# A change to a kernel

A Trainium2 kernel in raw Bass. Each change is traced through the code before it is run; then its result is given, and at the end why.

## The kernel

This version passes the check below. Parts that the changes do not touch are left out, as marked.

~~~python
from contextlib import ExitStack
import concourse.bass as bass
from concourse import mybir
F32 = mybir.dt.float32
F32R = mybir.dt.float32r
ALU = mybir.AluOpType
ACT = mybir.ActivationFunctionType
AX_X = mybir.AxisListType.X
P = 128
D = 512
KC = D // P
DK = 32
HC = P // DK
NCH = D // P
HALF = 2 * HC
KP = 3 * DK
PAIR = 2 * NCH
EPS = 1e-5
LAG_SPLIT = -5
LAG_LOAD_X = -6
LAG_SCORE = 3
LAG_PV = 4
LAG_OUT = 8
LAG_NORM = 9
# ... lines 25 to 33 stand in the diff
    def back(self, lag):
        return Slot(self.u, self.k - lag)
    def over(self, d, plus=0, times=1):
        return self.u * (PAIR // d * times) + (self.k // d + plus) * times
    def valid(self, n):
        return not isinstance(self.u, int) or 0 <= PAIR * self.u + self.k < n
    def is_first(self):
        return isinstance(self.u, int) and PAIR * self.u + self.k == 0
def at_least(engine, sem, value):
    if not isinstance(value, int) or value > 0:
        engine.wait_ge(sem, value)
def all_at_least(engine, *waits):
    for _, value in waits:
        if not isinstance(value, int):
            engine.compute_val(value)
# ... lines 49 to 67 stand in the diff
    CX = 3
    xt, xh, xl, y, wvh, wvl, bv_row = (keep[n] for n in ("xt", "xh", "xl", "y", "wvh", "wvl", "bv_row"))
    xt_in, xh_ready, xl_ready, v_stored, v_summed, v_out = (
        keep[n] for n in ("xt_in", "xh_ready", "xl_ready", "v_stored", "v_summed", "v_out"))
    with ExitStack() as ctx:
        def sb(name, shape, dt):
            return ctx.enter_context(nc.sbuf_tensor(name, shape, dt))
        def sem(name):
            return ctx.enter_context(nc.semaphore(name))
        cx = sb("cx", [P, CX, NK], F32)
        cx1 = [sb(n, [P, KC, N1], F32R) for n in ("cx1h", "cx1l")]
        cx2 = keep["cx2"]
        w_raw = [sb(f"w_raw{i}", [P, KC, D], F32) for i in range(2)]
        wkh, wkl = sb("wkh", [P, KC, D], F32R), sb("wkl", [P, KC, D], F32R)
        kth, ktl = sb("kth", [P, 2, NK], F32R), sb("ktl", [P, 2, NK], F32R)
        bk_col = sb("bk_col", [P, KC], F32)
        pk = [ctx.enter_context(nc.psum_tensor(f"pk{i}", [P, D], F32)) for i in range(PK)]
        pv = [ctx.enter_context(nc.psum_tensor(f"pvv{i}", [P, D], F32)) for i in range(2)]
        wk_in, cx_in = ([sem(f"{n}_in{i}") for i in range(KC)] for n in ("wk", "cx"))
        biases_in, wv_in, wq_in = (sem(n) for n in ("biases_in", "wv_in", "wq_in"))
        kv_high, kv_low, q_high, q_low = (sem(n) for n in ("kv_high", "kv_low", "wq_high", "wq_low"))
        k_summed, k_high_out, k_low_out = sem("k_summed"), sem("k_high_out"), sem("k_low_out")
        k_stored = [sem(f"k_stored{i}") for i in range(2)]
        sel_ready = sem("sel_ready")
# ... lines 92 to 98 stand in the diff
            @block.sync
            def _(sp):
                def load_xt(n):
                    if n >= 2:
                        sp.wait_ge(xh_ready, n - 1)
                        sp.wait_ge(xl_ready, n - 1)
                    sp.dma_start(xt[:, n % 2, :], a["x_t"][0, P * n:P * (n + 1), :]).then_inc(xt_in[n % 2], 16)
                def by_chunk(w):
                    return w.rearrange("(c p) n -> p c n", p=P)
                for kc in range(KC):
                    sp.dma_start(w_raw[0][:, kc, :], a["Wk"][P * kc:P * (kc + 1), :]).then_inc(wk_in[kc], 16)
                    if kc >= CX:
                        sp.wait_ge(kv_high, 3 * (kc - CX) + 3)
                        sp.wait_ge(kv_low, 3 * (kc - CX) + 3)
                    sp.dma_start(cx[:, kc % CX, :], a["ctx_t"][P * kc:P * (kc + 1), :]).then_inc(cx_in[kc], 16)
                sp.dma_start(bk_col[:], a["bk"]).then_inc(biases_in, 16)
                sp.dma_start(keep["bq_col"][:], a["bq"]).then_inc(keep["bq_in"], 16)
                sp.dma_start(bv_row[:], a["bv"].partition_broadcast(P)).then_inc(biases_in, 16)
# ... lines 117 to 132 left out
                sp.wait_ge(keep["kb0_zeroed"], 1)
                src = kh_dram.rearrange("(c j d) (b k) -> b j d c k", j=HC, d=DK, k=S2)[0]
                for j in range(HC):
                    sp.dma_start(keep["kb0"][DK * j:DK * (j + 1), :, S2 * j:S2 * (j + 1)].bitcast(F32),
                                 src[j]).then_inc(keep["kb_in"][0], 16)
                for i, (r, n) in enumerate(tiles_v):
                    sp.wait_ge(v_out, i + 1)
                    sp.dma_start(v_dram[r:r + n, :], y[0:n, i % 4, :]).then_inc(v_stored[i % 4], 16)
            @block.scalar
            def _(act):
                def high(part, signal):
                    raw, hi, _ = part
                    nc.scalar.copy(hi, raw).then_inc(signal, 1)
                def k_high(i):
                    c, lo, hi = tiles_k[i]
# ... lines 148 to 150 left out
                    nc.scalar.activation(kth[:, c % 2, lo:hi], pk[i % PK][:, 0:hi - lo], ACT.Identity,
                                         bias=bk_col[:, c:c + 1]).then_inc(k_high_out, 1)
                def x_high(n):
                    act.wait_ge(xt_in[n % 2], 16 * (n // 2 + 1))
                    nc.scalar.copy(xh[:, 0, n, :], xt[:, n % 2, :]).then_inc(xh_ready, 1)
                for kc in range(KC):
                    act.wait_ge(wk_in[kc], 16)
                    high(first[3 * kc], kv_high)
                    act.wait_ge(cx_in[kc], 16)
                    high(first[3 * kc + 1], kv_high)
                    high(first[3 * kc + 2], kv_high)
                act.wait_ge(biases_in, 32)
                for i in range(PK):
                    k_high(i)
                act.wait_ge(wv_in, 16)
                for kc in range(KC):
                    high(first[3 * KC + kc], kv_high)
# ... lines 168 to 170 left out
                for i in range(PK, 2 * PK):
                    k_high(i)
                    if i - PK < KC:
                        high(second[i - PK], q_high)
# ... lines 175 to 177 left out
            def _(dve):
                def low(i):
                    raw, hi, lo = first[i]
                    dve.wait_ge(kv_high, i + 1)
                    nc.vector.tensor_tensor(lo, raw, hi.bitcast(F32), ALU.subtract).then_inc(kv_low, 1)
                def k_low(i):
                    c, lo, hi = tiles_k[i]
# ... lines 185 to 187 left out
                    nc.vector.scalar_tensor_tensor(
                        out=ktl[:, c % 2, lo:hi], in0=pk[i % PK][:, 0:hi - lo], scalar=bk_col[:, c:c + 1],
                        in1=kth[:, c % 2, lo:hi].bitcast(F32), op0=ALU.add, op1=ALU.subtract).then_inc(k_low_out, 1)
# ... lines 191 to 193 left out
                for i in range(PK):
# ... lines 195 to 197 left out
                for i in range(PK, 2 * PK):
                    k_low(i)
                for i, (r, n) in enumerate(tiles_v):
                    dve.wait_ge(v_summed, i + 1)
                    if i >= 4:
                        dve.wait_ge(v_stored[i % 4], 16 * (i // 4))
                    nc.vector.tensor_tensor(y[0:n, i % 4, :], pv[i % 2][0:n, :], bv_row[0:n, :],
                                            ALU.add).then_inc(v_out, 1)
            @block.gpsimd
            def _(pool):
                nc.gpsimd.memset(keep["kb0"][:].bitcast(F32), 0.0).then_inc(keep["kb0_zeroed"], 1)
                nc.gpsimd.memset(keep["minus_half"][:], -0.5)
                sel = keep["sel"]
# ... lines 211 to 220 left out
                x_low(1)
                for i, (raw, hi, lo) in enumerate(second):
                    pool.wait_ge(q_high, i + 1)
                    nc.gpsimd.tensor_tensor(lo, raw, hi.bitcast(F32), ALU.subtract).then_inc(q_low, 1)
                x_low(2)
                x_low(3)
            @block.tensor
# ... lines 228 to 237 stand in the diff
                for kc in range(KC):
                    for i in range(PK):
                        if i < 2:
                            pe.wait_ge(kv_low, 3 * kc + 2 + i)
                        k_products(i, kc)
                for i in range(PK, 2 * PK):
                    pe.wait_ge(k_low_out, i - PK + 1)
                    for kc in range(KC):
                        k_products(i, kc)
                pe.wait_ge(kv_low, 4 * KC)
# ... lines 248 to 254 stand in the diff
    NM = B * QT
    NS = NM - QT
    assert QT == NCH and B % 2 == 0
    SCALE = float(DK) ** -0.5
    QI = 3 * DK
    KR = QI + 1
    QB = S // DK
    wqh, wql, woh, wol, bq_col = (keep[n] for n in ("wqh", "wql", "woh", "wol", "bq_col"))
    xt, xh, xl, y, sel, minus_half, bv_row = (
        keep[n] for n in ("xt", "xh", "xl", "y", "sel", "minus_half", "bv_row"))
    ch, cl = keep["ch"], keep["cl"]
    xt_in, xh_ready, xl_ready, v_stored, v_summed, v_out = (
# ... lines 267 to 273 stand in the diff
    with ExitStack() as ctx:
        def sb(name, shape, dt):
            return ctx.enter_context(nc.sbuf_tensor(name, shape, dt))
        def psum(name):
            return ctx.enter_context(nc.psum_tensor(name, [P, 512], F32))
        def sem(name):
            return ctx.enter_context(nc.semaphore(name))
        qh, ql = (sb(n, [P, 2, 2, S], F32R) for n in ("qh", "ql"))
        z = sb("z", [P, 2, HC, 2, S], F32R)
        ks = sb("ks", [P, 2, NCH * HC, S2], F32R)
        kb = [keep["kb0"], sb("kb1", [P, NCH, HC * S2], F32R)]
        vb = sb("vb", [P, 2, D], F32)
        nm, nmt = sb("nm", [P, QT, DK], F32), sb("nmt", [P, 2, QT, DK], F32)
        prob = sb("prob", [P, HC, S], F32)
# ... lines 288 to 298 stand in the diff
        p_s = [psum(f"p_s{i}") for i in range(2)]
        p_a = [psum(f"p_a{i}") for i in range(2)]
        xn_in = [sem(f"xn_in{i}") for i in range(2)]
        kb_in = keep["kb_in"]
        ks_in = [sem(f"ks_in{i}") for i in range(2)]
        vb_in = [sem(f"vb_in{i}") for i in range(2)]
        wo_in = [sem(f"wo_in{i}") for i in range(2)]
# ... lines 306 to 312 left out
        wo_high, qh_ready, prob_ready, ch_ready, normed = (
            sem(n) for n in ("wo_high", "qh_ready", "prob_ready", "ch_ready", "normed"))
        max_turned, part_ready, rec_ready = (sem(n) for n in ("max_turned", "part_ready", "rec_ready"))
        squared, const_pool = sem("squared"), sem("const_pool")
        ql_ready, max_ready, rden_ready, cx_ready, y_ready, stats_ready = (
            sem(n) for n in ("ql_ready", "max_ready", "rden_ready", "cx_ready", "y_ready", "stats_ready"))
        mv_ready, ve_ready, nmr_ready, const_dve, y_last_scaled, y_last_done, nmean_ready, rows_tail = (
            sem(n) for n in ("mv_ready", "ve_ready", "nmr_ready", "const_dve", "y_last_scaled", "y_last_done", "nmean_ready", "rows_tail"))
        xb_ready, rstd_ready, scaled, y_done, cl_ready, kb1_zeroed, xb_last_ready, wo_low = (
            sem(n) for n in ("xb_ready", "rstd_ready", "scaled", "y_done", "cl_ready", "kb1_zeroed",
# ... lines 323 to 327 left out
        x_last = [xt[:, 0, :], xt[:, 1, :], bv_row[:], vb[:, B % 2, :]]
        def rows(m):
            if isinstance(m.u, int) and PAIR * m.u + m.k >= NS:
                return x_last[m.k % QT]
            return y[:, m.k % 4, :]
        def last_batch_chunk(g, lag):
            if isinstance(g.u, int) and 0 <= PAIR * g.u + g.k - lag - (NG - NCH) < NCH:
                return PAIR * g.u + g.k - lag - (NG - NCH)
            return None
        def last_tile(n):
            if isinstance(n.u, int) and 0 <= PAIR * n.u + n.k - NG < QT:
                return PAIR * n.u + n.k - NG
            return None
# ... lines 341 to 353 stand in the diff
                for k in range(PAIR):
                    slot(Slot(u, k))
            with engine.Fori(loop_from, loop_to) as u:
                for k in range(PAIR):
                    slot(Slot(u, k))
            for k in range(PAIR * loop_to, end):
                slot(Slot(k // PAIR, k % PAIR))
        kh_dram, kl_dram = (k.rearrange("d (b k) -> b d k", k=S2) for k in (kh_dram, kl_dram))
        block = ctx.enter_context(nc.Block())
        @block.sync
        def _(sp):
            def load_kb(b):
# ... lines 366 to 368 left out
                for j in range(HC):
                    sp.dma_start(kb[i][DK * j:DK * (j + 1), :, S2 * j:S2 * (j + 1)].bitcast(F32),
                                 src.rearrange("(c j d) k -> j d c k", j=HC, d=DK)[j]).then_inc(kb_in[i], 16)
            def load_ks(b):
                i = b.k // NCH % 2
                all_at_least(sp, (s_summed, b.over(NCH, -1, NCH * HC)))
                for part, src in enumerate((kh_dram, kl_dram, kh_dram)):
                    sp.dma_start(ks[DK * part:DK * (part + 1), i, :, :].bitcast(F32),
# ... lines 377 to 384 stand in the diff
                sp.dma_start(vb[0:S2, i, :], v_dram[b.over(NCH)]).then_inc(vb_in[i], 16)
            def load_xt(n):
                all_at_least(sp, (xh_ready, n.over(1, -1)), (xl_ready, n.over(1, -1)))
                sp.dma_start(xt[:, n.k % 2, :], xt_dram[n.over(1)]).then_inc(xt_in[n.k % 2], 16)
            for n in range(KC, -LAG_LOAD_X):
                load_xt(Slot(0, n))
            def load_wo(kc):
# ... lines 392 to 403 left out
            def load_z(part, i, src):
                for j in range(HC):
                    sp.dma_start(z[DK * part:DK * (part + 1), i, j, :, :].bitcast(F32),
                                 src[DK * j:DK * (j + 1), i, :, :].bitcast(F32)).then_inc(z_in[i], 16)
            def slot(g):
                if g.k % 2 == 0 and g.back(2).valid(NG):
                    load_maxima(g.back(2))
                if g.k % NCH == 0 and g.valid(NG):
                    load_ks(g)
                if g.k % NCH == 2 and g.valid(NG):
                    load_v(g.back(2))
                if g.k % NCH == 1 and g.back(1 - NCH).valid(NG):
                    if g.back(1).is_first():
                        sp.wait_ge(kb1_zeroed, 1)
                    load_kb(g.back(1 - NCH))
                if g.k % 2 == 1 and g.back(1).valid(NG):
                    c = g.back(1)
                    i = c.k // 2 % 2
                    all_at_least(sp, (qh_ready, c.over(1, 2)), (s_summed, c.over(2, -1, HALF)))
                    for part in range(2):
                        load_z(part, i, qh)
                    all_at_least(sp, (ql_ready, c.over(1, 2)))
                    load_z(2, i, ql)
                if g.back(LAG_STORE).valid(NS):
                    store(g.back(LAG_STORE))
                if g.back(WO_SLOTS[0] + 1).is_first():
# ... lines 430 to 441 left out
            for n, t in enumerate((2, 3, 1)):
# ... lines 443 to 447 left out
        def _(pe):
            def project_q(g, kc):
                i, c = g.k // NCH % 2, g.k % NCH
                if kc == 0:
# ... lines 452 to 454 left out
                    at_least(pe, ql_ready, g.over(1))
                for n, (w, x) in enumerate(((wqh, xh), (wqh, xl), (wql, xh))):
                    last = nc.tensor.matmul(p_q[:], w[:, kc, P * c:P * (c + 1)], x[:, i, kc, :],
                                            start=(kc == 0 and n == 0), stop=(kc == KC - 1 and n == 2))
                if kc == KC - 1:
                    last.then_inc(q_summed, 1)
            def rowmax_scores(g, t):
                if t == 0:
                    pe.wait_ge(qh_ready, g.over(1, 1))
                    if g.k % NCH == 0:
                        pe.wait_ge(kb_in[g.k // NCH % 2], g.over(PAIR, 1, 16 * KB_DMAS))
                if t < 2:
                    at_least(pe, max_ready, g.over(1, -1, QT) + t + 3)
                else:
                    pe.wait_ge(max_ready, g.over(1, 0, QT) + t - 1)
                nc.tensor.matmul(p_a[t % 2][:, 0:HC * S2], qh[:, g.k // 2 % 2, g.k % 2, P * t:P * (t + 1)],
                                 kb[g.k // NCH % 2][:, g.k % NCH, :], start=True, stop=True).then_inc(a_summed, 1)
            def scores(g, j):
                i, h = g.k // 2 % 2, HC * (g.k % NCH) + j
                if j == 0:
                    if g.is_first():
                        pe.wait_ge(const_pool, 1)
                    pe.wait_ge(z_in[i], g.over(4, 1, 16 * Z_DMAS))
                    pe.wait_ge(mx_in[i], g.over(4, 1, 16 * MX_DMAS))
                    if g.k % NCH == 0:
                        pe.wait_ge(ks_in[g.k // NCH % 2], g.over(PAIR, 1, 16 * KS_DMAS))
                at_least(pe, prob_ready, g.over(1, 0, HC) + j - 1)
                nc.tensor.matmul(p_s[j % 2][0:S2, :], ks[0:KR, g.k // NCH % 2, h, :], z[0:KR, i, j, g.k % 2, :],
                                 start=True, stop=True).then_inc(s_summed, 1)
            def values(g):
# ... lines 485 to 492 stand in the diff
                    nc.tensor.matmul(p_v[DK * j:DK * (j + 1), :], vb[0:S2, g.k // NCH % 2, DK * h:DK * (h + 1)],
                                     prob[0:S2, j, :], start=True, stop=True)
            def sums(g):
                pe.wait_ge(part_ready, g.over(1, 1))
                at_least(pe, rec_ready, g.over(1))
                for j in range(HC):
                    last = nc.tensor.matmul(p_den[DK * j:DK * (j + 1), 0:QB], sel[:], part[:, QB * j:QB * (j + 1)],
                                            start=True, stop=True)
                last.then_inc(pv_summed, 1)
            def project_out(m, kc):
# ... lines 503 to 508 stand in the diff
                        pe.wait_ge(ch_ready, m.over(QT, 1, KC))
                        pe.wait_ge(cl_ready, m.over(QT, 1, KC))
                    at_least(pe, y_ready, m.over(1))
                for n, (x, w) in enumerate(((ch, woh), (ch, wol), (cl, woh))):
                    last = nc.tensor.matmul(p_o[:], x[:, i, kc, P * t:P * (t + 1)], w[:, kc, :],
                                            start=(kc == 0 and n == 0), stop=(kc == KC - 1 and n == 2))
                if kc == KC - 1:
                    last.then_inc(o_summed, 1)
            def project_last(c):
                pe.wait_ge(ch_ready, NG - NCH + c + 1)
                pe.wait_ge(cl_ready, NG - NCH + c + 1)
                steps = [(t, c) for t in range(QT - 1)]
                if c >= NCH - 2:
                    steps += [(QT - 1, kc) for kc in (range(NCH - 1) if c == NCH - 2 else (c,))]
                for t, kc in steps:
                    bank, left, count = last_banks[t]
                    if kc == 0:
                        pe.wait_ge(left, count)
                    for n, (x, w) in enumerate(((ch, woh), (ch, wol), (cl, woh))):
                        last = nc.tensor.matmul(bank[:], x[:, (B - 1) % 2, kc, P * t:P * (t + 1)], w[:, kc, :],
# ... lines 529 to 546 stand in the diff
                if s.valid(NG):
                    scores(s, 0)
                    scores(s, 1)
                if not g.valid(NG):
                    values(v)
                for kc in range(KC):
                    if kc == 2 and not g.valid(NG):
# ... lines 554 to 567 stand in the diff
            run(pe, slot)
            project_last(NCH - 1)
        @block.scalar
        def _(act):
            def exp(g, j):
                act.wait_ge(s_summed, g.over(1, 0, HC) + j + 1)
                if j == 0:
                    if g.is_first():
                        act.wait_ge(const_pool, 2)
                    at_least(act, pv_summed, g.over(1))
                    at_least(act, part_ready, g.over(1))
                nc.scalar.activation(prob[0:S2, j, :], p_s[j % 2][0:S2, :], ACT.Exp, scale=SCALE).then_inc(prob_ready, 1)
            def split_x_high(n):
                i = n.k // KC % 2
                act.wait_ge(xt_in[n.k % 2], n.over(2, 1, 16))
                if n.k % KC == 0:
                    at_least(act, q_summed, n.over(KC, -1, NCH))
                nc.scalar.copy(xh[:, i, n.k % KC, :], xt[:, n.k % 2, :]).then_inc(xh_ready, 1)
            def q_high(g):
                i = g.k // 2 % 2
                act.wait_ge(q_summed, g.over(1, 1))
                at_least(act, a_summed, g.over(1, -3, QT))
                if g.k % 2 == 0:
                    at_least(act, z_in[i], g.over(4, 0, 16 * Z_DMAS))
                nc.scalar.activation(qh[:, i, g.k % 2, :], p_q[:], ACT.Identity,
                                     bias=bq_col[:, g.k % NCH:g.k % NCH + 1]).then_inc(qh_ready, 1)
# ... lines 594 to 604 stand in the diff
                nc.scalar.activation(xn[:, m.k % 2, :], y[:, i, :], ACT.Square, bias=ysum[:, i, :], scale=-float(D),
                                     accum_out=ssd[:, i, :]).then_inc(squared, 1)
            def load_residual(m):
                if m.is_first():
                    act.wait_ge(wo_low, KC)
                    act.wait_ge(wo_high, KC)
                all_at_least(act, (squared, m.over(1, -1)))
                act.dma_start(xn[:, m.k % 2, :], x_dram[m.over(1)]).then_inc(xn_in[m.k % 2], 16)
# ... lines 613 to 623 left out
                i = m.k % 4
                act.wait_ge(nmr_ready, m.over(1, 1))
                nc.scalar.activation(rows(m), rows(m), ACT.Identity, bias=nmr[:, i, :],
                                     scale=rstd[:, i, :]).then_inc(normed, 1)
            def store_v(i):
                r, n = tiles_v[i]
                act.wait_ge(v_out, i + 1)
                act.dma_start(v_dram.rearrange("b k d -> (b k) d")[r:r + n, :],
# ... lines 632 to 638 stand in the diff
                s, v, m, n = g.back(LAG_SCORE), g.back(LAG_PV), g.back(LAG_NORM), g.back(LAG_SPLIT)
                if g.valid(NG):
                    q_high(g)
                if s.valid(NG):
                    exp(s, 0)
                    exp(s, 1)
                if m.valid(NS):
                    square(m)
                if g.back(LAG_NORM - 2).valid(NS):
                    load_residual(g.back(LAG_NORM - 2))
# ... lines 649 to 653 left out
                if g.back(LAG_NORMALIZE).valid(NS):
                    normalize(g.back(LAG_NORMALIZE))
                if g.is_first():
                    split_x_high(Slot(0, KC))
                if n.valid(NG):
                    split_x_high(n)
                if g.back(LAG_LOAD_X).valid(NG):
                    load_xt(g.back(LAG_LOAD_X))
                t = last_tile(g.back(LAG_LOAD_X))
                if t is not None and t < QT - 1:
                    load_last(t)
                if last_tile(g.back(-1)) == 0:
# ... lines 666 to 674 stand in the diff
            def square_last(t):
                act.wait_ge(y_ready, NS + t + 1)
                act.wait_ge(ve_ready, NS - 4 + t + 1)
                nc.scalar.activation(xn[:, t % 2, :], x_last[t], ACT.Square, bias=ysum[:, t, :], scale=-float(D),
                                     accum_out=ssd[:, t, :]).then_inc(squared, 1)
            def normalize_last(t):
                act.wait_ge(nmr_ready, NS - 2 + t + 1)
# ... lines 682 to 684 left out
            nc.scalar.copy(gamma_tail[:], gamma[:]).then_inc(rows_tail, 1)
# ... lines 686 to 688 left out
            nc.scalar.copy(beta_tail[:], beta[:]).then_inc(rows_tail, 1)
# ... lines 690 to 697 left out
        @block.vector
        def _(dve):
            nc.vector.memset(nm[:], 0.0).then_inc(const_dve, 1)
            dve.wait_ge(const_dve, 1)
            dve.wait_ge(keep["bq_in"], 16)
            def add_residual(m):
                i = m.k % 4
                dve.wait_ge(o_summed, m.over(1, 1))
                dve.wait_ge(xb_ready, m.over(1, 1))
                at_least(dve, stored[i], m.over(4, 0, 16))
                nc.vector.scalar_tensor_tensor(out=y[:, i, :], in0=p_o[:], scalar=0.0, in1=xn[:, m.k % 2, :],
                                               op0=ALU.add, op1=ALU.add,
                                               accum_out=ysum[:, i, :]).then_inc(y_ready, 1)
            def sum_keys(g):
                dve.wait_ge(prob_ready, g.over(1, 1, HC))
                at_least(dve, pv_summed, g.over(1))
                nc.vector.tensor_reduce(part[:], prob[0:KP, :, :].rearrange("p h (i r) -> p (h i) r", r=DK),
                                        AX_X, ALU.add, apply_transpose=True).then_inc(part_ready, 1)
            def invert_sums(g):
                dve.wait_ge(pv_summed, g.over(1, 1))
                at_least(dve, rden_ready, g.over(1))
                nc.vector.reciprocal(rec[:], p_den[:, 0:QB]).then_inc(rec_ready, 1)
                dve.wait_ge(rec_ready, g.over(1, 1))
                at_least(dve, cx_ready, g.over(1))
                nc.vector.transpose(rden[:].rearrange("p (i r) -> p i r", r=DK),
                                    rec[:].unsqueeze(2).broadcast_to([P, QB, DK])).then_inc(rden_ready, 1)
            def variance_of_squares(m):
                i = m.k % 4
                dve.wait_ge(squared, m.over(1, 1))
                nc.vector.tensor_scalar(ve[:, i, :], ssd[:, i, :], 1.0 / D ** 3, EPS, ALU.mult, ALU.add).then_inc(ve_ready, 1)
            def minus_mean_over_std(m):
                i = m.k % 4
                dve.wait_ge(rstd_ready, m.over(1, 1))
                nc.vector.tensor_scalar(nmr[:, i, :], ysum[:, i, :], rstd[:, i, :], -1.0 / D, ALU.mult,
                                        ALU.mult).then_inc(nmr_ready, 1)
# ... lines 733 to 741 stand in the diff
                if g.k % 2 == 0:
                    at_least(dve, z_in[i], g.over(4, 0, 16 * Z_DMAS))
                nc.vector.scalar_tensor_tensor(
                    out=ql[:, i, g.k % 2, :], in0=p_q[:], scalar=bq_col[:, g.k % NCH:g.k % NCH + 1],
                    in1=qh[:, i, g.k % 2, :].bitcast(F32), op0=ALU.add, op1=ALU.subtract).then_inc(ql_ready, 1)
            def row_maxima(g, t):
                dve.wait_ge(a_summed, g.over(1, 0, QT) + t + 1)
                if t == 0 and g.k % 2 == 0:
                    at_least(dve, max_turned, g.over(2))
                nc.vector.tensor_reduce(nm[:, t, g.k % 2:HALF:2],
                                        p_a[t % 2][:, 0:HC * S2].rearrange("p (h k) -> p h k", k=S2),
                                        AX_X, ALU.max, negate=True).then_inc(max_ready, 1)
            def add_bv(i):
# ... lines 755 to 761 stand in the diff
                dve.wait_ge(max_ready, g.over(1, 1, QT))
                at_least(dve, mx_in[i], g.over(4, 0, 16 * MX_DMAS))
                nc.vector.transpose(nmt[:, i, :, :], nm[:]).then_inc(max_turned, 1)
            def slot(g):
                v, m = g.back(LAG_PV), g.back(LAG_NORM)
                if m.valid(NS) and not g.valid(NG):
                    add_residual(m)
                if v.valid(NG):
# ... lines 770 to 775 stand in the diff
                    q_low(g)
                if v.valid(NG):
                    invert_sums(v)
# ... lines 779 to 794 stand in the diff
                dve.wait_ge(xb_last_ready, t + 1)
                dve.wait_ge(squared, NS - 4 + t + 1)
                nc.vector.scalar_tensor_tensor(out=x_last[t], in0=last_banks[t][0][:], scalar=0.0, in1=x_last[t],
                                               op0=ALU.add, op1=ALU.add, accum_out=ysum[:, t, :]).then_inc(y_ready, 1)
            def minus_mean(m, n):
                dve.wait_ge(y_ready, m + 1)
                nc.vector.tensor_scalar(nmean[:, m % 4, :], ysum[:, m % 4, :], -1.0 / D, None,
                                        ALU.mult).then_inc(nmean_ready, 1)
                dve.wait_ge(nmean_ready, n + 1)
            def center_scale(m, n):
# ... lines 805 to 807 left out
                nc.vector.scalar_tensor_tensor(out=rows(Slot(0, m)), in0=rows(Slot(0, m)), scalar=nmean[:, m % 4, :],
                                               in1=gamma_tail[:], op0=ALU.add, op1=ALU.mult).then_inc(y_last_scaled, 1)
            def divide_shift(m, n):
# ... lines 811 to 813 left out
                nc.vector.scalar_tensor_tensor(out=rows(Slot(0, m)), in0=rows(Slot(0, m)), scalar=rstd[:, m % 4, :],
                                               in1=beta_tail[:], op0=ALU.mult, op1=ALU.add).then_inc(y_last_done, 1)
# ... lines 816 to 846 left out
        def _(pool):
# ... lines 848 to 861 left out
                nc.gpsimd.tensor_tensor(rstd[:, i, :], ve[:, i, :], minus_half[:], ALU.pow).then_inc(rstd_ready, 1)
            def scale(m):
                pool.wait_ge(normed, m.over(1, 1))
                nc.gpsimd.tensor_tensor(rows(m), rows(m), gamma[:], ALU.mult).then_inc(scaled, 1)
            def shift(m):
                pool.wait_ge(scaled, m.over(1, 1))
                nc.gpsimd.tensor_tensor(rows(m), rows(m), beta[:], ALU.add).then_inc(y_done, 1)
# ... lines 869 to 875 stand in the diff
                    pool.wait_ge(rows_in, 48)
                pool.wait_ge(xn_in[m.k % 2], m.over(2, 1, 16))
                nc.gpsimd.tensor_tensor(xn[:, m.k % 2, :], xn[:, m.k % 2, :], bo[:], ALU.add).then_inc(xb_ready, 1)
            def add_bo_last(t):
                pool.wait_ge(x_last_in[t], 16)
                nc.gpsimd.tensor_tensor(x_last[t], x_last[t], bo[:], ALU.add).then_inc(xb_last_ready, 1)
            def slot(g):
                v, m, n, b = g.back(LAG_PV), g.back(LAG_NORM), g.back(LAG_SPLIT), g.back(LAG_NORM - 1)
                if g.back(LAG_SCALE).valid(NS):
                    scale(g.back(LAG_SCALE))
                    shift(g.back(LAG_SCALE))
# ... lines 887 to 892 left out
                if g.is_first():
# ... lines 894 to 896 left out
                t = last_tile(g.back(LAG_SPLIT + 1))
# ... lines 898 to 901 left out
                for kc in wo_in_slot(g):
                    pool.wait_ge(wo_high, kc + 1)
                    nc.gpsimd.tensor_tensor(keep["wol"][:, kc, :], xn[:, kc % 2, :],
                                            keep["woh"][:, kc, :].bitcast(F32), ALU.subtract).then_inc(wo_low, 1)
            run(pool, slot, NG + LAG_PV - 1)
            def scale_last(t):
                pool.wait_ge(normed, NS - 2 + t + 1)
                nc.gpsimd.tensor_tensor(x_last[t], x_last[t], gamma[:], ALU.mult).then_inc(scaled, 1)
# ... lines 910 to 928 left out
            nc.gpsimd.tensor_tensor(x_last[0], x_last[0], beta[:], ALU.add).then_inc(y_done, 1)
            inverse_std_last(3)
            scale_last(1)
def xattn(nc, a, out):
    B, S, _ = a["x"].shape
    S2 = a["ctx_t"].shape[1] // B
    kh_dram = nc.dram_tensor("k_high", (D, B * S2), F32, kind="Internal").ap()
# ... lines 936 to 942 stand in the diff
                             ("xl", [P, 2, KC, S], F32R),
                             ("y", [P, 4, D], F32),
                             ("kb0", [P, NCH, HC * S2], F32R),
# ... lines 946 to 958 stand in the diff
            keep[n] = [ctx.enter_context(nc.semaphore(f"{n}{i}")) for i in range(count)]
        project_context(nc, a, keep, kh_dram, kl_dram, v_dram.rearrange("b k d -> (b k) d"), B, S2)
        attend(nc, a, keep, kh_dram, kl_dram, v_dram, out, B, S, S2)
def kernel(**inputs):
    import numpy as np
    import concourse.bacc as bacc
    from concourse.bass_utils import run_bass_kernel_spmd
    x = np.ascontiguousarray(inputs["x"])
    context = np.asarray(inputs["ctx_1024"])
    w = {n: np.asarray(inputs[f"L0_xattn_{n}"])
         for n in ("Wq", "bq", "Wk", "bk", "Wv", "bv", "Wo", "bo", "ln_gamma", "ln_beta")}
    arrays = {"x": x, "x_t": np.ascontiguousarray(x.transpose(0, 2, 1)),
# ... lines 971 to 977 stand in the diff
    xattn(nc, a, out)
    r = run_bass_kernel_spmd(nc, [{f"in_{n}": v for n, v in arrays.items()}], core_ids=[0])
    return r.results[0]["out_0_dram"]
~~~

## The check

Each version is built for the chip and then run in the instruction-level simulator with its race detector on. The run must end, and the outputs must be finite and agree with the reference within bounds. A version can fail by a data race, a semaphore race, a deadlock, NaN or inf, wrong values, a read of memory that it has not written, or a refusal by the build. The simulator fills memory that was never written with NaN and refuses most reads of bytes that still belong to an earlier tile. The race detector takes semaphore waits and drains, with what follows from them, as order. Queue order serves between TensorE's matmuls and transposes, except in the row-tile case below; on another engine it does not order a compute instruction's write after an earlier compute instruction's read, whatever the distance. It also counts as data races, when nothing orders them, two engines on one PSUM bank and 32-partition quadrant, reads included; two matmuls from different row tiles of one tiling mode into one bank and quadrant; and two Pool instructions in which different Q7 cores both read or both write the same 16 partitions, the cores being counted from each operand's start partition. A wait on an engine's compute instruction covers its earlier compute instructions. Most reads of SBUF or PSUM bytes last written under another tensor's name are refused, padding included.

## Change 1, to the kernel above

~~~diff
--- before.py
+++ after.py
@@ -25,9 +25,10 @@
 LAG_NORMALIZE = 10
 LAG_SCALE = 11
 LAG_STORE = 11
-WO_SLOTS = (3, 5)
-V_FIRST = 4
-V_SLOTS = (0, 0, 1, 1, 2, 2)
+WO_SLOTS = (1, 3)
+ROWS_SLOT = 5
+V_FIRST = 2
+V_LATE = 8
 class Slot:
     def __init__(self, u, k):
         self.u, self.k = u, k
@@ -49,19 +50,21 @@
     for sem, value in waits:
         at_least(engine, sem, value)
 def v_tiles(B, S2):
-    return [(r, min(P, B * S2 - r)) for r in range(0, B * S2, P)]
-def v_products(nc, keep, bank, parts, r, m):
-    (cxh, cxl), wvh, wvl = parts, keep["wvh"], keep["wvl"]
-    for kc in range(KC):
-        for n, (x, w) in enumerate(((cxh, wvh), (cxh, wvl), (cxl, wvh))):
-            last = nc.tensor.matmul(bank[0:m, :], x[:, kc, r:r + m], w[:, kc, :],
-                                    start=(kc == 0 and n == 0), stop=(kc == KC - 1 and n == 2))
+    first = V_FIRST * P
+    width = (B * S2 - first) // V_LATE
+    assert width <= P and first + V_LATE * width == B * S2
+    return [(P * i, P) for i in range(V_FIRST)] + [(first + width * k, width) for k in range(V_LATE)]
+def v_products(nc, keep, bank, cxh, cxl, kc, m):
+    wvh, wvl = keep["wvh"], keep["wvl"]
+    for n, (x, w) in enumerate(((cxh, wvh), (cxh, wvl), (cxl, wvh))):
+        last = nc.tensor.matmul(bank[0:m, :], x, w[:, kc, :],
+                                start=(kc == 0 and n == 0), stop=(kc == KC - 1 and n == 2))
     return last
 def project_context(nc, a, keep, kh_dram, kl_dram, v_dram, B, S2):
     NK = B * S2
     NT = 3
     N1 = V_FIRST * P
-    cuts = [0, N1, N1 + (NK - N1) // 4 * 2, NK]
+    cuts = [0, N1, (N1 + NK) // 2, NK]
     tiles_k = [(c, cuts[i], cuts[i + 1]) for c in range(KC) for i in range(NT)]
     tiles_v = v_tiles(B, S2)[:V_FIRST]
     PK = 2 * NT
@@ -92,7 +95,7 @@
         first = [part for kc in range(KC) for part in (
             (w_raw[0][:, kc, :], wkh[:, kc, :], wkl[:, kc, :]),
             (cx[:, kc % CX, 0:N1], cx1[0][:, kc, :], cx1[1][:, kc, :]),
-            (cx[:, kc % CX, N1:NK], cx2[0][:, kc, :], cx2[1][:, kc, :]))]
+            (cx[:, kc % CX, N1:NK].rearrange("p (k n) -> p k n", k=V_LATE), cx2[0][:, :, kc, :], cx2[1][:, :, kc, :]))]
         first += [(w_raw[1][:, kc, :], wvh[:, kc, :], wvl[:, kc, :]) for kc in range(KC)]
         second = [(w_raw[0][:, kc, :], keep["wqh"][:, kc, :], keep["wql"][:, kc, :]) for kc in range(KC)]
         with nc.Block() as block:
@@ -228,10 +231,16 @@
             def _(pe):
                 def k_products(i, kc):
                     c, lo, hi = tiles_k[i]
-                    (cxh, cxl), at = (cx1, lo) if hi <= N1 else (cx2, lo - N1)
+                    bank = pk[i % PK][:, 0:hi - lo]
+                    if hi <= N1:
+                        cxh, cxl = (t[:, kc, :] for t in cx1)
+                    else:
+                        half = V_LATE // 2
+                        k = half * (lo > N1)
+                        cxh, cxl = (t[:, k:k + half, kc, :] for t in cx2)
+                        bank = bank.rearrange("p (k n) -> p k n", k=half)
                     for n, (w, x) in enumerate(((wkh, cxh), (wkh, cxl), (wkl, cxh))):
-                        last = nc.tensor.matmul(pk[i % PK][:, 0:hi - lo], w[:, kc, P * c:P * (c + 1)],
-                                                x[:, kc, at:at + hi - lo],
+                        last = nc.tensor.matmul(bank, w[:, kc, P * c:P * (c + 1)], x,
                                                 start=(kc == 0 and n == 0), stop=(kc == KC - 1 and n == 2))
                     if kc == KC - 1:
                         last.then_inc(k_summed, 1)
@@ -248,7 +257,10 @@
                 for i, (r, m) in enumerate(tiles_v):
                     if i >= 2:
                         pe.wait_ge(v_out, i - 1)
-                    v_products(nc, keep, pv[i % 2], cx1, r, m).then_inc(v_summed, 1)
+                    for kc in range(KC):
+                        cxh, cxl = (t[:, kc, r:r + m] for t in cx1)
+                        last = v_products(nc, keep, pv[i % 2], cxh, cxl, kc, m)
+                    last.then_inc(v_summed, 1)
 def attend(nc, a, keep, kh_dram, kl_dram, v_dram, out, B, S, S2):
     NG = B * NCH
     QT = S // P
@@ -267,7 +279,6 @@
         keep[n] for n in ("xt_in", "xh_ready", "xl_ready", "v_stored", "v_summed", "v_out"))
     tiles_v = v_tiles(B, S2)
     VT = len(tiles_v)
-    assert VT <= V_FIRST + len(V_SLOTS) and max(V_SLOTS) < LAG_PV
     xt_dram = a["x_t"].rearrange("b (c p) s -> (b c) p s", p=P)
     x_dram = a["x"].rearrange("b (t p) d -> (b t) p d", p=P)
     out_dram = out.rearrange("b (t p) d -> (b t) p d", p=P)
@@ -288,11 +299,9 @@
         part = sb("part", [KP, HC * QB], F32)
         rec = sb("rec", [P, QB], F32)
         rden = sb("rden", [P, S], F32)
-        cx = sb("cxt", [P, 2, S], F32)
+        cx = sb("cxt", [P, S], F32)
         xn = sb("xn", [P, 2, D], F32)
         gamma, beta, bo = (sb(n, [P, D], F32) for n in ("gamma_row", "beta_row", "bo_row"))
-        stats = sb("stats", [P, 4, 6], F32)
-        mv = sb("mv", [P, 4, 2], F32)
         ve, rstd, nmr = (sb(n, [P, 4, 1], F32) for n in ("ve", "rstd", "nmr"))
         ysum, ssd, nmean = (sb(n, [P, 4, 1], F32) for n in ("ysum", "ssd", "nmean"))
         p_q, p_v, p_den, p_o = (psum(n) for n in ("p_q", "p_v", "p_den", "p_o"))
@@ -341,13 +350,12 @@
         def v_in_slot(g):
             if not isinstance(g.u, int):
                 return []
-            return [V_FIRST + n for n, k in enumerate(V_SLOTS[:VT - V_FIRST]) if k == PAIR * g.u + g.k]
+            return [V_FIRST + n for n in range(V_LATE) if n == PAIR * g.u + g.k]
         def wo_in_slot(g):
             for half in range(2):
                 if g.back(WO_SLOTS[half]).is_first():
                     return [2 * half, 2 * half + 1]
             return []
-        p_vp = [p_o, p_v]
         def run(engine, slot, end=NG + LAG_PV):
             loop_from, loop_to = 2, NG // PAIR - 1
             for u in range(loop_from):
@@ -377,8 +385,8 @@
                                  src[b.over(NCH)].rearrange("(h d) k -> d h k", d=DK)).then_inc(ks_in[i], 16)
             def load_v(b):
                 i = b.k // NCH % 2
-                if isinstance(b.u, int) and b.u == 0:
-                    tiles = range(-(-S2 // P) if b.is_first() else VT)
+                if isinstance(b.u, int) and PAIR * b.u + b.k <= 2 * NCH:
+                    tiles = range(VT if b.u else -(-S2 * (b.k // NCH + 1) // P))
                     for j in range(min(4, len(tiles))):
                         sp.wait_ge(v_stored[j], 16 * len(tiles[j::4]))
                 all_at_least(sp, (pv_summed, b.over(NCH, -1, NCH)))
@@ -485,8 +493,6 @@
                 pe.wait_ge(prob_ready, g.over(1, 1, HC))
                 if g.k % NCH == 0:
                     pe.wait_ge(vb_in[g.k // NCH % 2], g.over(PAIR, 1, 16))
-                if g.is_first():
-                    pe.wait_ge(v_out, VT)
                 at_least(pe, cx_ready, g.over(1))
                 for j in range(HC):
                     h = HC * (g.k % NCH) + j
@@ -503,6 +509,7 @@
                 i, t = m.k // QT % 2, m.k % QT
                 if kc == 0:
                     if m.is_first():
+                        pe.wait_ge(v_out, VT)
                         pe.wait_ge(wo_high, KC)
                         pe.wait_ge(wo_low, KC)
                     if t == 0:
@@ -529,18 +536,19 @@
                                                 start=(kc == 0 and n == 0), stop=(kc == KC - 1 and n == 2))
                     if kc == KC - 1:
                         last.then_inc(o_summed, 1)
-            def project_v(i):
-                pe.wait_ge(v_out, i - 1)
-                r, n = tiles_v[i]
-                v_products(nc, keep, p_vp[i % 2], keep["cx2"], r - V_FIRST * P, n).then_inc(v_summed, 1)
+            def project_v(i, kc):
+                if kc == 0:
+                    pe.wait_ge(v_out, i)
+                m = tiles_v[i][1]
+                cxh, cxl = (t[:, i - V_FIRST, kc, :] for t in keep["cx2"])
+                last = v_products(nc, keep, p_o, cxh, cxl, kc, m)
+                if kc == KC - 1:
+                    last.then_inc(v_summed, 1)
             def slot(g):
                 s, v, o = g.back(LAG_SCORE), g.back(LAG_PV), g.back(LAG_OUT)
                 if g.valid(NG):
                     for kc in range(KC):
                         project_q(g, kc)
-                tiles = v_in_slot(g)
-                if tiles:
-                    project_v(tiles[0])
                 if v.valid(NG) and g.valid(NG):
                     values(v)
                     sums(v)
@@ -554,14 +562,14 @@
                         sums(v)
                     if o.valid(NS):
                         project_out(o, kc)
+                    for i in v_in_slot(g):
+                        project_v(i, kc)
                     if s.valid(NG) and g.valid(NG) and kc in (1, 2):
                         scores(s, kc + 1)
                     if s.valid(NG) and not g.valid(NG) and kc in (2, 3):
                         scores(s, kc)
                     if g.valid(NG):
                         rowmax_scores(g, kc)
-                    if tiles and kc == 1:
-                        project_v(tiles[1])
                 c = last_batch_chunk(g, LAG_PV + 1)
                 if c is not None:
                     project_last(c)
@@ -594,11 +602,11 @@
             def ctx_high(g):
                 i = g.k // NCH % 2
                 act.wait_ge(cx_ready, g.over(1, 1))
-                if g.is_first():
-                    act.wait_ge(v_summed, VT)
+                if isinstance(g.u, int) and PAIR * g.u + g.k < V_LATE:
+                    act.wait_ge(v_summed, V_FIRST + PAIR * g.u + g.k + 1)
                 if g.k % NCH == 0:
                     at_least(act, o_summed, g.over(NCH, -1, QT))
-                nc.scalar.copy(ch[:, i, g.k % NCH, :], cx[:, g.k % 2, :]).then_inc(ch_ready, 1)
+                nc.scalar.copy(ch[:, i, g.k % NCH, :], cx[:]).then_inc(ch_ready, 1)
             def square(m):
                 i = m.k % 4
                 act.wait_ge(y_ready, m.over(1, 1))
@@ -632,7 +640,6 @@
                              y[0:n, i % 4, :]).then_inc(v_stored[i % 4], 16)
             def split_wo_high(kc):
                 act.wait_ge(wo_in[kc % 2], 16 * (kc // 2 + 1))
-                act.wait_ge(v_summed, VT)
                 nc.scalar.copy(keep["woh"][:, kc, :], xn[:, kc % 2, :]).then_inc(wo_high, 1)
             act.wait_ge(keep["bq_in"], 16)
             def slot(g):
@@ -666,9 +673,9 @@
                     load_last(QT - 1)
                 for kc in wo_in_slot(g):
                     split_wo_high(kc)
-                for i in v_in_slot(g):
+                for i in v_in_slot(g.back(1)):
                     store_v(i)
-                if g.back(WO_SLOTS[0]).is_first():
+                if g.back(ROWS_SLOT).is_first():
                     for row, src in ((gamma, "ln_gamma"), (beta, "ln_beta"), (bo, "bo")):
                         act.dma_start(row[:], a[src].partition_broadcast(P)).then_inc(rows_in, 16)
             run(act, slot, NG + LAG_PV - 1)
@@ -733,9 +740,9 @@
             def divide(g):
                 i = g.k % 2
                 dve.wait_ge(rden_ready, g.over(1, 1))
-                at_least(dve, ch_ready, g.over(1, -1))
-                at_least(dve, cl_ready, g.over(1, -1))
-                nc.vector.tensor_tensor(cx[:, i, :], p_v[:], rden[:], ALU.mult).then_inc(cx_ready, 1)
+                at_least(dve, ch_ready, g.over(1))
+                at_least(dve, cl_ready, g.over(1))
+                nc.vector.tensor_tensor(cx[:], p_v[:], rden[:], ALU.mult).then_inc(cx_ready, 1)
             def q_low(g):
                 i = g.k // 2 % 2
                 dve.wait_ge(qh_ready, g.over(1, 1))
@@ -755,7 +762,7 @@
                 dve.wait_ge(v_summed, i + 1)
                 dve.wait_ge(v_stored[i % 4], 16 * (i // 4))
                 n = tiles_v[i][1]
-                nc.vector.tensor_tensor(y[0:n, i % 4, :], p_vp[i % 2][0:n, :], bv_row[0:n, :],
+                nc.vector.tensor_tensor(y[0:n, i % 4, :], p_o[0:n, :], bv_row[0:n, :],
                                         ALU.add).then_inc(v_out, 1)
             def turn_maxima(g):
                 i = g.k // 2 % 2
@@ -770,6 +777,8 @@
                     sum_keys(v)
                 if g.back(LAG_NORMALIZE).valid(NS):
                     minus_mean_over_std(g.back(LAG_NORMALIZE))
+                for i in v_in_slot(g.back(1)):
+                    add_bv(i)
                 if m.valid(NS) and g.valid(NG):
                     add_residual(m)
                 if g.valid(NG):
@@ -779,16 +788,11 @@
                     divide(v)
                 if m.valid(NS):
                     variance_of_squares(m)
-                tiles = v_in_slot(g)
                 if g.valid(NG):
                     for t in range(QT):
                         row_maxima(g, t)
-                        if tiles and t == 1:
-                            add_bv(tiles[0])
                     if g.k % 2 == 1:
                         turn_maxima(g)
-                if tiles:
-                    add_bv(tiles[1])
             run(dve, slot, NG + LAG_PV - 1)
             def add_last(t):
                 dve.wait_ge(o_summed, NS + t + 1)
@@ -869,7 +873,7 @@
             def ctx_low(g):
                 i = g.k // NCH % 2
                 pool.wait_ge(ch_ready, g.over(1, 1))
-                nc.gpsimd.tensor_tensor(cl[:, i, g.k % NCH, :], cx[:, g.k % 2, :],
+                nc.gpsimd.tensor_tensor(cl[:, i, g.k % NCH, :], cx[:],
                                         ch[:, i, g.k % NCH, :].bitcast(F32), ALU.subtract).then_inc(cl_ready, 1)
             def add_bo(m):
                 if m.is_first():
@@ -936,7 +940,7 @@
     kl_dram = nc.dram_tensor("k_low", (D, B * S2), F32, kind="Internal").ap()
     v_dram = nc.dram_tensor("v_all", (B, S2, D), F32, kind="Internal").ap()
     with ExitStack() as ctx:
-        keep = {n: ctx.enter_context(nc.sbuf_tensor(n, [P, KC, D], F32R)) for n in ("wqh", "wql", "woh", "wol")}
+        keep = {n: ctx.enter_context(nc.sbuf_tensor(n, [P, KC, D], F32R)) for n in ("wqh", "wql", "wvh", "wvl", "woh", "wol")}
         for n, shape, dt in (("bq_col", [P, KC], F32),
                              ("xt", [P, 2, S], F32),
                              ("xh", [P, 2, KC, S], F32R),
@@ -946,13 +950,13 @@
                              ("bv_row", [P, D], F32),
                              ("sel", [KP, DK], F32), ("minus_half", [P, 1], F32)):
             keep[n] = ctx.enter_context(nc.sbuf_tensor(n, shape, dt))
-        keep["wvh"], keep["wvl"] = keep["woh"], keep["wol"]
         n2, part = B * S2 - V_FIRST * P, 2 * KC * S
-        assert n2 <= 2 * S
+        assert KC * n2 <= part
         for n in ("ch", "cl"):
             buffer = ctx.enter_context(nc.sbuf_tensor(n, [P, part], F32R))
             keep[n] = buffer[:].rearrange("p (b c s) -> p b c s", b=2, c=KC)
-            keep.setdefault("cx2", []).append(buffer[:, 0:KC * n2].rearrange("p (c n) -> p c n", c=KC))
+            late = buffer[:, part - KC * n2:part]
+            keep.setdefault("cx2", []).append(late.rearrange("p (k c n) -> p k c n", k=V_LATE, c=KC))
         for n in ("bq_in", "xh_ready", "xl_ready", "kb0_zeroed", "v_summed", "v_out"):
             keep[n] = ctx.enter_context(nc.semaphore(n))
         for n, count in (("xt_in", 2), ("v_stored", 4), ("kb_in", 2)):
@@ -971,7 +975,7 @@
               "ctx_t": np.ascontiguousarray(context.reshape(-1, D).T)}
     for n, v in w.items():
         arrays[n] = np.ascontiguousarray(v.reshape(KC, P).T if n in ("bq", "bk") else v)
-    nc = bacc.Bacc("TRN2", target_bir_lowering=False, num_devices=1)
+    nc = bacc.Bacc("TRN2", target_bir_lowering=False, num_devices=1, dynamic_dma_scratch_size=2048)
     a = {n: nc.dram_tensor(f"in_{n}", v.shape, mybir.dt.from_np(v.dtype), kind="ExternalInput").ap()
          for n, v in arrays.items()}
     out = nc.dram_tensor("out_0_dram", x.shape, F32, kind="ExternalOutput").ap()
~~~

### Trace

1. Hunks in order.
- Constants: WO_SLOTS (1,3), ROWS_SLOT 5, V_FIRST 2, V_LATE 8.
- v_tiles and v_products: new tile shapes, and one kc per call.
- cuts, `first`, k_products: cx2 becomes [P, 8, KC, width].
- Context v loop: kc moved outside v_products.
- attend: assert dropped; cxt single-buffered; stats and mv dropped; p_vp dropped.
- v_in_slot: one tile in each of slots 0..7.
- load_v: different v_stored waits.
- values loses its v_out wait; project_out gains it.
- project_v: uses bank p_o, spread over kc.
- ctx_high: per-chunk v_summed wait. split_wo_high loses its v_summed wait.
- store_v and add_bv: one slot later than the product.
- divide, ctx_low: single cx.
- keep: separate wvh/wvl, cx2 at the tail of ch/cl. DMA scratch 2048.

2. Sizes. D = S = 512, KC = HC = NCH = QT = 4, PAIR = 8. The old assert permits NK up to 1536. The literal shape is not printed; B = 16, S2 = 77 fits every printed constant (NK = 1232, old VT = 10 = 4+6). Then first = 256, width = 976/8 = 122, and 256+8·122 = 1232, so the assert holds. VT = 10. cuts = 0, 256, 744, 1232; the last two tiles are 488 wide, or 4·122, inside one 512-word bank. `lo > N1` gives k = 0 or 4. Moving operand [P,4,122] matches the output view.

3. Is ch overwritten before late tiles are read? late starts at 4096−3904 = 192, and chunk k covers 192+488k to 192+488(k+1). ctx_high(g) writes 512g to 512(g+1) after v_summed reaches g+3, meaning chunks 0..g have been multiplied. 512(g+1) ≤ 192+488(g+1) holds for g+1 ≤ 8, with equality at 8. ctx_low follows through `pool.wait_ge(ch_ready, g.over(1, 1))`. Both views carry the buffer's own name, so the name rule is respected.

4. Space, in bytes per partition. keep: six weights 49152, xt 4096, xh and xl 32768, y 8192, kb0 4928, bv_row 2048, ch and cl 32768, small 148; total 134100. attend adds qh/ql 16384, z 32768, ks 9856, kb1 4928, vb 4096, nm/nmt 1536, prob 8192, part/rec 320, rden 2048, cxt 2048, xn 4096, rows 6144, small 96; total 92512. The sum is 226612 against 229376−2048 = 227328 if the scratch argument is taken from the 224 KiB. The old sum was 212404 against about 208 KiB, so the new margin is larger by 128 bytes. Tail rows are allocated in unseen lines or alias others, equally in both versions. The context phase adds 75472 to keep, or 209572, which fits.

5. p_o reuse. project_v(i, 0) has `pe.wait_ge(v_out, i)`: tiles 0..i−1 have been evacuated. PE slot g waits for g+2, given by DVE add_bv(g+1) in its slot g, whose v_summed came from PE slot g−1. Ahead of it on DVE is only sum_keys(g−4), whose probabilities are from slot g−1. There is no cycle. project_out(0), slot 8, waits v_out ≥ 10, reached by add_bv(9) in DVE slot 8. The bank is never shared by two open groups.

6. Single cx. divide(g) waits ch_ready and cl_ready ≥ g, so both readers of chunk g−1 are finished. Their slots are partly left out, but each needs only cx_ready of the prior chunk.

7. Does v in DRAM arrive before load_v? Batch 0, SP slot 2: ceil(77/128) = 1 tile, v_stored[0] ≥ 16. Batch 1, slot 6: rows up to 154, tiles 0 and 1, both sems ≥ 16. Batch 2, slot 10 (u=1, k=0, 8 ≤ 8): all tiles, thresholds 48, 48, 32, 32. Later batches follow on SP. Reads are covered. add_bv(i) waits for the preceding store on its semaphore, so partial increments do not mix. For i = 2, 3 that wait is for 0, which passes at once.

8. The same v_stored waits also guarded y. Who keeps add_residual from overwriting y while a store reads it? Store schedule on ACT: tile 8 (y[0]) is stored in slot 7, tile 9 (y[1]) in slot 8. add_residual(0) runs in DVE slot 9 and writes y[:, 0, :]. Its waits are `o_summed` ≥ 1, `xb_ready` ≥ 1 and `at_least(dve, stored[i], m.over(4, 0, 16))`, which is 0 for m = 0..3 and emits nothing.

9. Follow each chain. o_summed 1 comes from project_out(0), whose new wait is v_out ≥ 10: DVE has written y, not that the DMA has read it. xb_ready comes from Pool after xn_in; load_residual(0) is issued in ACT slot 7 before store_v(8) in the same slot, so it says nothing about that store. The Trainium skill (DMA: Bandwidth & Descriptors) says only the full semaphore increment shows that a DMA has finished, and queue placement is no substitute. add_bv(8) waited v_stored[0] ≥ 32, which is tiles 0 and 4.

10. Who waits v_stored[0] ≥ 48? Only load_v(batch 2), SP slot 10, whose vb_in is taken by PE in values(8), slot 12. DVE's first dependence on that is invert_sums(8) in slot 12, after add_residual(0), (1) and (2) in slots 9, 10, 11. Before the change, load_v(batch 1) in slot 6 waited for all VT tiles, PE values(4) in slot 8 took vb_in[1], and DVE's invert_sums(4) in slot 8 came before add_residual(0). That chain is now cut to two tiles. Tile 9 against add_residual(1) is open in the same way.

11. Weights: woh/wol no longer alias wvh/wvl, so removing v_summed from split_wo_high is sound. xn users keep their waits as far as lines are shown; load_wo's own are left out.

12. Weighing: layout, space, PSUM and the wait graph close. The fault ahead is a write after read on y: DVE's add_residual(0) against ACT's DMA store of v tile 8, with no printed semaphore between them. In time the store would probably finish well before, so values would likely stay right, but the race detector counts order and not time. A data race is the forecast.

Verdict before the run: it fails with a data race (chance of passing: 8 in 100).

### Result

The version failed with a data race.

~~~text
RaceCondition: Single-core race (core 0)
WRITE(y) without proper synchronization with prior op READ(y) that updates v_stored0 to 48, but this WRITE only waited on v_stored0 >= 32. The prior op is SDMA packets on HWDGE queue of Activation (qActDynamicHW) engines 0,1 (#18 on engine 0).
Prior Instruction I-3400 : ACT DMACopy wait:S[v_out]>=9 out=[dt.float32@v_all_set+505856:[[512, 122], [1, 512]]] in=[dt.float32@y_set:[[2048, 122], [1, 512]]] queue=qActDynamicHW mode=Copy oob_is_err=True cce_op=AluOpType.bypass single_packet=False ant_dge_precooked=True  update:S[v_stored0]+=16
Current Instruction I-4509 : DVE TensorScalarPtr wait:S[xb_ready]>=1 out=[dt.float32@y_set:[[2048, 128], [1, 512]], dt.float32@ysum_set:[[4, 128], [1, 1]]] in=[dt.float32@p_o_set:[[512, 128], [1, 512]], 0, dt.float32@xn_set:[[1024, 128], [1, 512]]] op0=AluOpType.add reverse0=False op1=AluOpType.add reverse1=False apply_transpose=False is_tensor_scalar_addr=False is_scalar_tensor_tensor=True is_tensor_tensor_scan=False negate_second_output=False  update:S[y_ready]++1
~~~

## Trying a fix

Steps 8 to 10 found it: I-3400 is the store of tile 8, whose completion takes `v_stored0` to 48; I-4509 is `add_residual(0)`, and DVE's 32 comes from `add_bv(8)`. A wait in `add_residual` for each slot's full v count covers all four `y` slots directly.

~~~diff
--- before.py
+++ after.py
@@ -712,4 +712,6 @@
                 dve.wait_ge(o_summed, m.over(1, 1))
                 dve.wait_ge(xb_ready, m.over(1, 1))
+                if isinstance(m.u, int) and PAIR * m.u + m.k < 4:
+                    dve.wait_ge(v_stored[i], 16 * len(tiles_v[i::4]))
                 at_least(dve, stored[i], m.over(4, 0, 16))
                 nc.vector.scalar_tensor_tensor(out=y[:, i, :], in0=p_o[:], scalar=0.0, in1=xn[:, m.k % 2, :],
~~~

The counts become 48, 48, 32 and 32, every increment each semaphore receives, so no uncounted one can race. ACT issues the last store, tile 9, in slot 8, before `square(0)` needs DVE's slot 9 result, so no cycle appears. All four writes precede the hardware loop, and no space is added. The remaining risk is a second race hidden by the first, perhaps in a left-out line around `xn` or the single `cx`. Chance of passing: 88 in 100.

The patched version passed the check.

The pass confirms the missing order on `y` and shows no second fault; the patched version was not run on a chip. The patch cures the fault and keeps the rest of the change. It gives up nothing that was safe, since each of the first four residual writes adds a wait only for the v stores from its own slot of `y`. Making `load_v` of batch 1 wait for all tiles again would deadlock by the code (not run). SP slot 6 would wait for the store of tile 9, which ACT issues in slot 8 after `exp(5, 0)`. That waits for `scores(5, 0)`, which PE issues in slot 8 behind `values(4)`, and `values(4)` waits for the `vb_in` of that same load. The race on `y[:, 0, :]` alone was reported, so the one on `y[:, 1, :]` rests on the code.

## Why change 1 failed

The deciding rule, on the Trainium skill's DMA page, is that only the full completion increment shows that a DMA has finished; `v_out` covers DVE's write of tile 8, not the DMA's read of it. In the passing kernel `load_v` of batch 1 waited for all VT tiles, and `vb_in`, `values(4)` and `invert_sums(4)` carried that to DVE before slot 9.

On a chip. There is no order here either, and wrong v rows could be stored, though timing makes it unlikely (not run).

The trace in hindsight. Steps 8 to 10 decided it and hold: the pair, the counts and the severed `load_v` chain. Step 10 lists `add_residual` (0) to (2); (3), in slot 12, also precedes `invert_sums(8)`, and the patch adds a wait there too. Step 6 is false in saying that each reader of `cx` needs only `cx_ready`: `ctx_high` also waits on `v_summed` and at times on `o_summed`, and `ctx_low` waits on `ch_ready`. The PE counts come from earlier PE slots, so no cycle follows. The patched version's pass supports the closings on space, the `cx2` overlap and the wait graph under the simulator. The tail rows in step 4, the readers in step 6 and `load_wo` in step 11 rested on left-out lines.

To carry over. When a wait on DMA store semaphores is narrowed to what its own load needs, list every later writer of the stores' source bytes and check that its waits, directly or through a chain, still reach the full count of the last store that reads those bytes.
